# A small GpSimd memset added to the row-gather loop, with a scratch column for it in SBUF

A Trainium2 kernel in raw Bass, reviewed for correctness before it was run.

## The reference

~~~python
import numpy as np
import jax
import jax.numpy as jnp
def _softmax(x, axis=-1):
    return jax.nn.softmax(x, axis=axis)
def _gelu(x):
    return jax.nn.gelu(x, approximate=True)
def _silu(x):
    return jax.nn.silu(x)
def _sigmoid(x):
    return jax.nn.sigmoid(x)
def _layernorm(x, axis=-1, eps=1e-05):
    m = jnp.mean(x, axis=axis, keepdims=True)
    v = jnp.var(x, axis=axis, keepdims=True)
    return (x - m) / jnp.sqrt(v + eps)
def _scatter_add(tgt, idx, src, axis=0):
    return tgt.at[idx].add(src)
def _segment_sum(src, seg, n):
    return jax.ops.segment_sum(src, seg, n)
kernel_name = 'mk_gnn_preln_d2_gnn_r32_9a9099'
def setup_inputs(seed: int=0):
    np.random.seed(seed)
    _w = jnp.asarray
    def _rec_inputs():
        import jax
        import jax.numpy as jnp
        _gk = jax.random.key(seed)
        x = -0.0003713 + 1 * jax.random.normal(jax.random.fold_in(_gk, 1), (50000, 128), jnp.float32)
        _s = jax.random.randint(jax.random.fold_in(_gk, 2), (25000,), 0, 50000, jnp.int32)
        _d = jax.random.randint(jax.random.fold_in(_gk, 3), (25000,), 0, 50000, jnp.int32)
        _loop = jnp.arange(50000, dtype=jnp.int32)
        src = jnp.concatenate([_s, _d, _loop])
        dst = jnp.concatenate([_d, _s, _loop])
        _o = jnp.argsort(dst, stable=True)
        src = src[_o]
        dst = dst[_o]
        edge_attr_64 = -5.16925e-05 + 1.00005 * jax.random.normal(jax.random.fold_in(_gk, 11), (1650000, 64), jnp.float32)
        return (x, src, dst, edge_attr_64)
    x, src, dst, edge_attr_64 = _rec_inputs()
    def _L0_gnn_setup():
        import jax, jax.numpy as jnp
        import numpy as np
        N_NODES = 3125
        N_EDGES = 50000
        IN_CH = 128
        HID_CH = 128
        NEG_SLOPE = 0.01
        key = jax.random.key(seed)
        ks = jax.random.split(key, 8)
        scale_in = 1.0 / np.sqrt(IN_CH)
        scale_h = 1.0 / np.sqrt(HID_CH)
        return {'x': jax.random.normal(ks[0], (N_NODES, IN_CH), dtype=jnp.float32), 'edge_index': jax.random.randint(ks[1], (2, N_EDGES), 0, N_NODES, dtype=jnp.int64), 'Wl1': jax.random.normal(ks[2], (HID_CH, IN_CH), dtype=jnp.float32) * scale_in, 'bl1': jnp.zeros((HID_CH,), dtype=jnp.float32), 'Wr1': jax.random.normal(ks[3], (HID_CH, IN_CH), dtype=jnp.float32) * scale_in, 'Wlh': jax.random.normal(ks[4], (2, HID_CH, HID_CH), dtype=jnp.float32) * scale_h, 'blh': jnp.zeros((2, HID_CH), dtype=jnp.float32), 'Wrh': jax.random.normal(ks[5], (2, HID_CH, HID_CH), dtype=jnp.float32) * scale_h}
    _L0_gnn_all = _L0_gnn_setup()
    _L0_gnn_in = {k: v for k, v in _L0_gnn_all.items() if k in ('Wl1', 'bl1', 'Wr1', 'Wlh', 'blh', 'Wrh')}
    del _L0_gnn_all
    def _L1_gnn_setup():
        import jax, jax.numpy as jnp
        import numpy as np
        NEG_SLOPE = 0.2
        key = jax.random.key(seed)
        ks = jax.random.split(key, 10)
        N, E, D, ED = (3125, 50000, 128, 64)
        x = jax.random.normal(ks[0], (N, D), dtype=jnp.float32)
        edge_index = jax.random.randint(ks[1], (2, E), 0, N, dtype=jnp.int32)
        edge_attr = jax.random.normal(ks[2], (E, ED), dtype=jnp.float32)
        s = 1.0 / np.sqrt(D)
        W = jax.random.normal(ks[3], (D, D), dtype=jnp.float32) * s
        att_src = jax.random.normal(ks[4], (D,), dtype=jnp.float32) * s
        att_dst = jax.random.normal(ks[5], (D,), dtype=jnp.float32) * s
        bias = jnp.zeros((D,), dtype=jnp.float32)
        We = jax.random.normal(ks[6], (ED, D), dtype=jnp.float32) / np.sqrt(ED)
        be = jnp.zeros((D,), dtype=jnp.float32)
        return {'x': x, 'edge_index': edge_index, 'edge_attr': edge_attr, 'W': W, 'att_src': att_src, 'att_dst': att_dst, 'bias': bias, 'We': We, 'be': be}
    _L1_gnn_all = _L1_gnn_setup()
    _L1_gnn_in = {k: v for k, v in _L1_gnn_all.items() if k in ('W', 'att_src', 'att_dst', 'bias', 'We', 'be')}
    del _L1_gnn_all
    return {'x': x, 'src': src, 'dst': dst, 'edge_attr_64': edge_attr_64, 'L0_gnn_Wl1': _L0_gnn_in['Wl1'], 'L0_gnn_bl1': _L0_gnn_in['bl1'], 'L0_gnn_Wr1': _L0_gnn_in['Wr1'], 'L0_gnn_Wlh': _L0_gnn_in['Wlh'], 'L0_gnn_blh': _L0_gnn_in['blh'], 'L0_gnn_Wrh': _L0_gnn_in['Wrh'], 'L1_gnn_W': _L1_gnn_in['W'], 'L1_gnn_att_src': _L1_gnn_in['att_src'], 'L1_gnn_att_dst': _L1_gnn_in['att_dst'], 'L1_gnn_bias': _L1_gnn_in['bias'], 'L1_gnn_We': _L1_gnn_in['We'], 'L1_gnn_be': _L1_gnn_in['be']}
def reference(x, src, dst, edge_attr_64, L0_gnn_Wl1, L0_gnn_bl1, L0_gnn_Wr1, L0_gnn_Wlh, L0_gnn_blh, L0_gnn_Wrh, L1_gnn_W, L1_gnn_att_src, L1_gnn_att_dst, L1_gnn_bias, L1_gnn_We, L1_gnn_be):
    import jax
    import jax.numpy as jnp
    def _L0_gnn_ref(x, edge_index, Wl1, bl1, Wr1, Wlh, blh, Wrh):
        import jax, jax.numpy as jnp
        import numpy as np
        N_NODES = 3125
        N_EDGES = 50000
        IN_CH = 128
        HID_CH = 128
        NEG_SLOPE = 0.01
        N = x.shape[0]
        src = edge_index[0]
        dst = edge_index[1]
        deg = jax.ops.segment_sum(jnp.ones_like(dst, dtype=x.dtype), dst, num_segments=N)
        inv_deg = (1.0 / jnp.maximum(deg, 1.0))[:, None]
        def sage_conv(h, Wl, b, Wr):
            agg = jax.ops.segment_sum(h[src], dst, num_segments=N) * inv_deg
            return agg @ Wl.T + b + h @ Wr.T
        h = jax.nn.leaky_relu(sage_conv(x, Wl1, bl1, Wr1), NEG_SLOPE)
        for i in range(Wlh.shape[0]):
            h = jax.nn.leaky_relu(sage_conv(h, Wlh[i], blh[i], Wrh[i]), NEG_SLOPE)
        return h
    def _L1_gnn_ref(x, edge_index, edge_attr, W, att_src, att_dst, bias, We, be):
        import jax, jax.numpy as jnp
        import numpy as np
        NEG_SLOPE = 0.2
        N = x.shape[0]
        edge_feat = edge_attr @ We + be
        h = x @ W
        loop = jnp.arange(N, dtype=edge_index.dtype)
        src = jnp.concatenate([edge_index[0], loop])
        dst = jnp.concatenate([edge_index[1], loop])
        a_s = h @ att_src
        a_d = h @ att_dst
        e = jax.nn.leaky_relu(a_s[src] + a_d[dst], NEG_SLOPE)
        seg_max = jax.ops.segment_max(e, dst, num_segments=N)
        e = jnp.exp(e - seg_max[dst])
        denom = jax.ops.segment_sum(e, dst, num_segments=N)
        alpha = e / (denom[dst] + 1e-16)
        out = jax.ops.segment_sum(h[src] * alpha[:, None], dst, num_segments=N)
        return out + bias
    edge_index = jnp.stack([src, dst])
    h = jnp.maximum(_layernorm(x, axis=-1), 0.0)
    x = x + _L0_gnn_ref(h, edge_index, L0_gnn_Wl1, L0_gnn_bl1, L0_gnn_Wr1, L0_gnn_Wlh, L0_gnn_blh, L0_gnn_Wrh)
    h = jnp.maximum(_layernorm(x, axis=-1), 0.0)
    x = x + _L1_gnn_ref(h, edge_index, edge_attr_64, L1_gnn_W, L1_gnn_att_src, L1_gnn_att_dst, L1_gnn_bias, L1_gnn_We, L1_gnn_be)
    return x
_drawn_inputs = setup_inputs
def setup_inputs(seed=0):
    import zlib
    import numpy as np
    out = dict(_drawn_inputs(seed))
    spreads = {'L0_gnn_bl1': (0.0, 0.1),
     'L0_gnn_blh': (0.0, 0.1),
     'L1_gnn_bias': (0.0, 0.1),
     'L1_gnn_be': (0.0, 0.1)}
    factors = {'L1_gnn_att_dst': 3.175}
    for name, (base, spread) in spreads.items():
        noise = np.random.default_rng([zlib.crc32(name.encode()), seed]).standard_normal(out[name].shape)
        drawn = base * np.exp(spread * noise) if base else spread * noise
        out[name] = jnp.asarray(drawn.astype(out[name].dtype))
    for name, factor in factors.items():
        out[name] = (out[name] * factor).astype(out[name].dtype)
    return out
~~~

## The kernel before

This version passed the check below.

Parts that the change does not touch are left out, as marked.

~~~python
import concourse.bass as bass
from concourse import mybir
from contextlib import ExitStack
F32 = mybir.dt.float32
BF16 = mybir.dt.bfloat16
I32 = mybir.dt.int32
ALU = mybir.AluOpType
ACT = mybir.ActivationFunctionType
AX = mybir.AxisListType
P = 128
N = 50000
E = 100000
D = 128
TILE = 2 * P
NG = -(-N // TILE)
NPAD = NG * TILE
TAIL = N - (NG - 1) * TILE
BEYOND = 1 << 20
NW = 3
SG = 4
NSG = NG // SG
SW = 2 * SG + 1
WG = 16
GW = 2 * WG + 1
GROUPS = -(-NG // WG)
LAST_W = 2 * (NG - (GROUPS - 1) * WG) + 1
NWIN = (GROUPS - 1) * GW + LAST_W
GROUP_ROWS = WG // 2
RUN = 5 * P
FRONT = P
HWIN = 5
GJ = SG * TILE // P
GTAIL = N - (NSG - 1) * SG * TILE
GR = 7
GAHEAD = 5
LNR = 4
BEHIND = 2
MOVES = 8
MOVES_S = 9
HALF = NG // 2
UNROLL = 12
WRING = UNROLL // SG * SW
MRING = 2 * SW
RING = 4
DEEP = 12
GRING = UNROLL // SG
NRING = 6
OWN = 7
SOON = 6
EARLY = 2 * SOON + 1
NT = -(-N // P)
NE = -(-E // P)
TAIL_T = N - (NT - 1) * P
NAT_P, NAT = 125, 800
CW = 132
FAR = float(1 << 18)
NOWHERE = -1000.0
BIG = 2.0 ** 126
CUT = 2.0 ** 100
LAYERS = 3
EP = (E // (RUN + 1) + 2) * (RUN + 1)
# ... lines 62 to 99 left out
    return 0, TILE
def part_columns(k, w):
    n = 2 * k + w
    return (P, TILE) if n == 0 else (0, P) if n == SW - 1 else (0, TILE)
AT = {"rows": 3, "net": 27, "moves": 4, "flag": 30, "idx": 38}
def group_at(g):
    return g if g < GR else NSG - 1 if g == GR else g - 1
def wait(eng, sem, value):
    if not isinstance(value, int) or value > 0:
        eng.wait_ge(sem, value)
class Count:
    def __init__(self, sem):
        self.sem, self.base, self.per, self.i, self.n = sem, 0, 0, 0, 0
    def begin(self, per, i):
        self.per, self.i, self.n = per, i, 0
    def inc(self, instruction, by=1):
        instruction.then_inc(self.sem, by)
        self.n += by
    def now(self):
        return self.at(self.n)
    def at(self, n):
        return self.i * self.per + (self.base + n)
    def end(self, steps):
        assert self.n == self.per, (self.n, self.per)
        self.base += self.per * steps
def build(nc, x, src, dst, wl1, bl1, wr1, wlh, blh, wrh, w_gat, att_s, att_d, bias, out):
    ctx = ExitStack()
    with ctx:
        def sb(name, shape, dt=F32):
            return ctx.enter_context(nc.sbuf_tensor(name, shape, dt))
        def sem(name):
            return ctx.enter_context(nc.semaphore(name))
        tab = [nc.dram_tensor(f"tab{i}", [NPAD, D], F32).ap() for i in range(2)]
        turned = [nc.dram_tensor(f"turned{i}", [NG * P, TILE], F32).ap() for i in range(2)]
        inv_d = nc.dram_tensor("inv_d", [NG, TILE], F32).ap()
        packed = nc.dram_tensor("packed", [FRONT + NG * RUN + P], I32).ap()
        gen_h = nc.dram_tensor("gen_h", [NT * P, CW], F32).ap()
        gen_s = nc.dram_tensor("gen_s", [NT * P, CW], F32).ap()
        edges = [nc.dram_tensor(f"edges{i}", [EP], I32).ap() for i in range(2)]
        tab_c = nc.dram_tensor("tab_c", [NPAD, CW], F32).ap()
        x1_d = nc.dram_tensor("x1_d", [NPAD, D], F32).ap()
        ident = sb("ident", [P, P])
        ones = sb("ones", [P, P])
        iota_i = sb("iota_i", [P, RUN], I32)
        iota = sb("iota", [P, RUN])
        iota_b = sb("iota_b", [P, TILE], BF16)
        part_i = sb("part_i", [P, 2], I32)
        part = sb("part", [P, 2])
        thr = sb("thr", [P, 2])
        eps = sb("eps", [P, 1])
        w_raw = sb("w_raw", [P, 7, P])
        wcat = sb("wcat", [P, LAYERS, 2 * D])
        w_t = sb("w_t", [P, P])
        wg = sb("wg", [P, D + 2])
        att = sb("att", [P, 2])
        b_bc = sb("b_bc", [P, LAYERS + 1, D])
        b_col = sb("b_col", [P, LAYERS - 1])
        d_nat = sb("d_nat", [NAT_P, NAT], I32)
        d_nxt = sb("d_nxt", [NAT_P, NAT], I32)
        s_nat = sb("s_nat", [NAT_P, NAT], I32)
        cmp_n = sb("cmp_n", [NAT_P, NAT])
        cmp_m = sb("cmp_m", [NAT_P, NAT])
        first = sb("first", [NAT_P, P])
        pad = sb("pad", [2, (EP - E) // 2], I32)
        row_d = sb("row_d", [HALF, 2, NAT], I32)
        row_i = sb("row_i", [HALF, 2], I32)
        row_c = sb("row_c", [HALF, 2])
        in_row = sb("in_row", [HALF, 2])
        e_first = sb("e_first", [HALF, 2])
        start_i = sb("start_i", [HALF, 2], I32)
        run_s = sb("run_s", [HALF, 2, RUN + 1], I32)
        run_d = sb("run_d", [HALF, 2, RUN + 1], I32)
        own_w = sb("own_w", [P, DEEP * 2 * CW])
        cut_w = sb("cut_w", [P, WRING * P])
        drel = own_w[0:HALF, 0:2 * RUN].rearrange("p (q e) -> p q e", q=2)
        valid = own_w[0:HALF, 2 * RUN:4 * RUN].rearrange("p (q e) -> p q e", q=2)
        in_tile = cut_w[0:HALF, 0:2 * RUN].rearrange("p (q e) -> p q e", q=2)
        w_a = cut_w[0:HALF, 2 * RUN:4 * RUN].rearrange("p (q e) -> p q e", q=2)
        word = sb("word", [HALF, 2, RUN], I32)
        ends = sb("ends", [HALF, 2, RUN], I32)
        bit = sb("bit", [HALF, 2, RUN], I32)
        deg = sb("deg", [HALF, 2, TILE])
        base7 = sb("base7", [HALF, 7])
        n7 = sb("n7", [HALF, 7])
        off7 = sb("off7", [HALF, 7])
        slice_f = sb("slice_f", [HALF, 7])
        slice_i = sb("slice_i", [HALF, 7], I32)
        fill5 = sb("fill5", [HALF, HWIN])
        over5 = sb("over5", [HALF, HWIN])
        head = sb("head", [HALF, HWIN, P], I32)
        tail = sb("tail", [HALF, 2, P], I32)
        low_i = sb("low_i", [HALF, HWIN, P], I32)
        src_i = sb("src_i", [HALF, HWIN, P], I32)
        after = sb("after", [HALF, HWIN, P])
        is_tail = sb("is_tail", [HALF, 2, P], I32)
        filled = sb("filled", [HALF, HWIN, P])
        dst_f = sb("dst_f", [HALF, HWIN, P])
        src_f = sb("src_f", [HALF, HWIN, P])
        half_n = sb("half_n", [HALF, 4])
        over = sb("over", [HALF, 4])
        lead = sb("lead", [HALF, 5])
        zero4 = sb("zero4", [HALF, 4])
        nth_i = sb("nth_i", [HALF, 1], I32)
        later = sb("later", [HALF, GROUP_ROWS])
        came = sb("came", [HALF, 2])
        prev = sb("prev", [HALF, 3 * (GROUP_ROWS - 1)])
        carry = sb("carry", [HALF, 3])
        shift_m = sb("shift_m", [HALF, GROUP_ROWS - 1, HALF])
        stat = sb("stat", [P, 8])
        stat_sb = sb("stat_sb", [1, 8])
        flag_f = sb("flag_f", [1, 8])
        flag = sb("flag", [1, 1], I32)
        idx = sb("idx", [P, GROUPS * GW], I32)
        dcol = sb("dcol", [P, GROUPS * GW])
        rows = sb("rows", [P, WRING, CW])
        sage = sb("sage", [P, 8960])
        x_g = sage[:, 0:7168].rearrange("p (r e) -> p r e", r=GR)
        own_t = sage[:, 0:1792].rearrange("p (v e) -> p v e", v=OWN)
        inv_b = sage[:, 1792:2816].rearrange("p (r e) -> p r e", r=RING)
        agg_t = sage[:, 2816:3840].rearrange("p (r e) -> p r e", r=RING)
        new_t = sage[:, 3840:5632].rearrange("p (v e) -> p v e", v=OWN)
        new_h = sage[:, 5632:6656].rearrange("p (r j d) -> p r j d", r=RING, j=2)
        w_out = sage[:, 6656:8448].rearrange("p (v j d) -> p v j d", v=OWN, j=2)
        act = sage[:, 3840:4352].rearrange("p (b j d) -> p b j d", b=2, j=2)
        x1 = sage[:, 4352:5376].rearrange("p (r j d) -> p r j d", r=RING, j=2)
        x1b = sage[:, 1792:2816].rearrange("p (r j d) -> p r j d", r=RING, j=2)
        h_c = sage[:, 5888:6400].rearrange("p (b j d) -> p b j d", b=2, j=2)
        h_t = sage[:, 6400:6912].rearrange("p (b e) -> p b e", b=2)
        g_c = sage[:, 6912:7968].rearrange("p (r j c) -> p r j c", r=RING, j=2)
        xin = sb("xin", [P, RING, 2, D])
        mask = sb("mask", [P, MRING, TILE])
        bst = sb("bst", [P, 2, 6])
        mv = sb("mv", [P, 2, 2, 2])
        st_g = sb("st_g", [P, LNR, GJ, 6])
        half_d = sb("half_d", [P, LNR, GJ])
        half_s = sb("half_s", [P, LNR, GJ])
        half_m = sb("half_m", [P, LNR, GJ])
        st_f = sb("st_f", [P, EARLY, 6])
        mv_f = sb("mv_f", [P, EARLY, 2])
        std_f = sb("std_f", [P, EARLY])
        rstd_f = sb("rstd_f", [P, EARLY])
        nmr_f = sb("nmr_f", [P, EARLY])
        std_g = sb("std_g", [P, LNR, GJ])
        rstd_g = sb("rstd_g", [P, LNR, GJ])
        nmr_g = sb("nmr_g", [P, LNR, GJ])
        deg_n = sb("deg_n", [P, 4, HALF])
        inv_n = sb("inv_n", [P, 4, HALF])
        std = sb("std", [P, 2, 2])
        rstd = sb("rstd", [P, 2, 2])
        nmr = sb("nmr", [P, 2, 2])
        own_c = own_w[:, :].rearrange("p (r j c) -> p r j c", r=DEEP, j=2)
        cut = cut_w[:, :].bitcast(BF16).rearrange("p (w n) -> p w n", w=WRING)
        prob = sage[:, 0:4608].rearrange("p (w n) -> p w n", w=MRING)
        node_of = sage[:, 4608:6144].bitcast(BF16).rearrange("p (r e) -> p r e", r=NRING)
        x1c = sage[:, 6144:7680].rearrange("p (r j d) -> p r j d", r=NRING, j=2)
        res = sage[:, 7680:8704].rearrange("p (r j d) -> p r j d", r=RING, j=2)
        part_o = sage[:, 8704:8960].rearrange("p (j d) -> p j d", j=2)
        score = mask
        mx = sb("mx", [P, 2 * SG])
        top = sb("top", [P, 2 * SG])
        zs = sb("zs", [P, 2, 2 * SG])
        lead_s = sb("lead_s", [P, 2 * SG])
        adm = sb("adm", [P, 2 * SG, 2])
        adm_r = sb("adm_r", [P, 2 * SG, 2])
        adm_b = sb("adm_b", [P, 2 * SG, 2, 3], BF16)
        dself = sb("dself", [P, 2 * SG])
        pself = sb("pself", [P, 2 * SG])
        pself_2 = sb("pself_2", [P, GRING, 2 * SG])
        edge_v = sb("edge_v", [P, SW, 2])
        ez = sb("ez", [P, SW])
        el = sb("el", [P, SW])
        ed = sb("ed", [P, GRING, SW])
        dsum = sb("dsum", [P, 2])
        rden = sb("rden", [P, 2])
        spare = mask[:, :, :].rearrange("p r e -> p (r e)")
        low = spare[:, 0:128]
        se = sb("se", [P, 2], I32)
        g_row = spare[:, 128:260]
        g_dst = spare[:, 260:392]
        g_sum = spare[:, 392:524]
        g_new = spare[:, 524:656]
        g_node = spare[:, 656:788]
        g_init = spare[:, 2068:2332].rearrange("p (j c) -> p j c", j=2)
        df = sb("df", [P, 1])
        wide = spare[:, 788:916]
        same = spare[:, 916:1044]
        tmp = spare[:, 1044:1172]
        g1 = sb("g1", [P, 8])
        w_idx = sb("w_idx", [P, 1], I32)
        g_x = spare[:, 1172:1300]
        g_x1 = spare[:, 1300:1428]
        g_x1b = spare[:, 1428:1556]
        g_h = spare[:, 1556:1684]
        g_t = spare[:, 1684:1940]
        g_st = sb("g_st", [P, 6])
        g_mv = sb("g_mv", [P, 2])
        g_out = spare[:, 1940:2068]
        bank = [ctx.enter_context(nc.psum_tensor(f"bank{i}", [P, 512], F32)) for i in range(8)]
        ps_agg = [None, bank[0:2], bank[0:3]]
        ps_zz = [None, bank[3:5], bank[3:5]]
        ps_own = [bank[2], bank[5]]
        ps_deg = bank[2]
        ps_n = bank[6:8]
        ps_p = bank[5:8]
        ps_y = bank[0:4]
        ps_g = bank[4:6]
        ps_z = [bank[0], bank[1], bank[3]]
        ps_e = bank[2]
        ps_o = bank[4:8]
        def pair(bk, w=D, stride=D, at=0):
            return bk[:, 0:2 * stride].rearrange("p (j w) -> p j w", j=2)[:, :, at:at + w]
        names = ("const_g const_v prep_v prep_ld nat_ld src_ld nxt_ld wt_ld row_ld run_ld "
                 "wt_ps wt_cp first_ps idx_g ix_ps front_d net_v pk_st win_ld end_v deg_v inv_st "
                 "x_ld0 x_ld1 x_ld2 x_ld3 xg0 xg1 xg2 xg3 xg4 xg5 xg6 hg0 hg1 hg2 hg3 hg4 hg5 hg6 ol0 ol1 ol2 ol3 ol4 ol5 ol6 il0 il1 il2 il3 ot_done oc_a mask_done agg_done "
                 "sum_v t_v l_v y_v w_v z_a dn_ps dn_v n_cp sq0 sq1 sq2 sq3 sq4 sq5 sq6 ln_v ln_a rs_v nmr_v h_a tr_done ht_cp dense_done wg_done g_cp st0 st1 st2 "
                 "st3 x1_v x1b_v stx0 stx1 stx2 stx3 "
                 "one_v turn cl0 cl1 cl2 cl3 cl4 cl5 cl6 cl7 cl8 cl9 cl10 cl11 cx0 cx1 cx2 cx3 cx4 cx5 cut_v sc_a zm_done "
                 "mx_v mt_a fs_v pf_a br_done hs_v pr_a t1_v "
                 "pv_done res_v cd_v bn_v out0 out1 out2 out3 zrow flag_v flag_ps wg_cp flag_rdy "
                 "low_g edge_st prep_seq turn_v turn_s chain_v chain_ps shift_g").split()
        S = {n: sem(n) for n in names}
        general = [f"ge_{n}{k}" for k in range(LAYERS + 1) for n in ("ld", "rows", "st")]
        general += [f"gn_{n}{k}" for k in range(LAYERS + 2) for n in ("ld", "st")]
        main = [f"{n}{k}" for n, ring in (("ol", OWN), ("sq", OWN), ("il", RING), ("cl", RING)) for k in range(ring)]
        general += ["ge_v", "ge_a", "ge_m", "gn_v", "gn_a", "gn_m"]
        main += ["stx2", "stx3", "dn_v", "y_v", "w_v", "dn_ps"]
        S.update((n, S[of]) for n, of in zip(general, main, strict=True))
        row_ld = [sem(f"row_ld{q}") for q in range(DEEP)]
        def rows_there(eng, g, ph):
            eng.wait_ge(row_ld[g.q], 16 * ((ph - 1) * gathered(g.q, NG) + gathered(g.q, g.t + 1)))
        def own_there(eng, g, ph):
            if ph == 1:
                eng.wait_ge(S["oc_a"], g.t + 1)
            else:
                eng.wait_ge(S[f"ol{g.v}"], 16 * ((ph - 2) * (NG // OWN) + g.uses(OWN) + 1))
        block = ctx.enter_context(nc.Block())
        def pair_rows(a, t):
            return a[t * TILE:(t + 1) * TILE, :].rearrange("(p j) d -> p j d", j=2)
        def kept(ph, t, ring):
            return (ph - 1) * NG + max(t - ring + 1, 0)
        def of_node(a, t):
            u, q = t // 2, t % 2
            return [a[:, 2 * q + j, u:u + 1] for j in range(2)]
        def node_rows(a, t):
            return a[bass.ds(t * TILE, TILE), :].rearrange("(j p) d -> p j d", j=2)
        def sync_program(eng):
            eng.dma_start(d_nat[:, :], dst.rearrange("(p a) -> p a", a=NAT)).then_inc(S["nat_ld"], 16)
            eng.wait_ge(S["const_v"], 1)
            eng.dma_start(d_nxt[0:NAT_P - 1, :],
                          dst[1:1 + (NAT_P - 1) * NAT].rearrange("(p a) -> p a", a=NAT)).then_inc(S["nxt_ld"], 16)
            eng.dma_start(d_nxt[NAT_P - 1:NAT_P, 0:NAT - 1],
                          dst[1 + (NAT_P - 1) * NAT:E].rearrange("(p a) -> p a", p=1)).then_inc(S["nxt_ld"], 16)
            def load_g(g):
                n = GTAIL // GJ if group_at(g) == NSG - 1 else P
                at = group_at(g) * SG * TILE
                eng.dma_start(x_g[0:n, g % GR, :], x[at:at + n * GJ, :].rearrange("(p j) d -> p (j d)", j=GJ)
                              ).then_inc(S[f"xg{g % GR}"], 16)
            load_g(0)
            for a, to in zip((src, dst), edges):
                eng.dma_start(to[0:E].rearrange("(p a) -> p a", a=NAT), a.rearrange("(p a) -> p a", a=NAT)
                              ).then_inc(S["edge_st"], 16)
# ... lines 361 to 451 left out
                g = s.at(-3)
                if g.there:
                    wait(eng, S["res_v"], g.t - NRING + 1)
                    eng.dma_start(x1c[:, g.n, :, :], pair_rows(x1_d, g.t)).then_inc(S[f"cx{g.n}"], 16)
                o = s.at(-8)
                if o.there:
                    eng.wait_ge(S["res_v"], o.t + 1)
                    if o.last:
                        eng.dma_start(out[N - TAIL:N, :], res[0:TAIL, o.r, 0, :]).then_inc(S[f"out{o.r}"], 16)
                    else:
                        eng.dma_start(node_rows(out, o.t), res[:, o.r, :, :]).then_inc(S[f"out{o.r}"], 16)
            steps(eng, 8, phase_c)
            for r in range(RING):
                eng.wait_ge(S[f"out{r}"], 16 * NG // RING)
        def gpsimd_program(eng):
            g = S["const_g"]
            eng.memset(ident[:, :], 0.0).then_inc(g, 1)
            eng.iota(iota_i[:, :], pattern=[[1, RUN]], base=0, channel_multiplier=0).then_inc(g, 1)
            eng.iota(part_i[:, :], pattern=[[P, 2]], base=0, channel_multiplier=1).then_inc(g, 1)
            eng.wait_ge(g, 1)
            eng.affine_select(out=ident[:, :], in_=ident[:, :], compare_op=ALU.not_equal, fill=1.0,
                              base=0, pattern=[[-1, P]], channel_multiplier=1).then_inc(g, 1)
            eng.memset(shift_m[:, :, :], 0.0).then_inc(S["shift_g"], 1)
            eng.wait_ge(S["shift_g"], 1)
            for k in range(1, GROUP_ROWS):
                eng.affine_select(out=shift_m[:, k - 1, :], in_=shift_m[:, k - 1, :], compare_op=ALU.not_equal,
                                  fill=1.0, base=k, pattern=[[-1, HALF]], channel_multiplier=1).then_inc(S["shift_g"], 1)
            eng.memset(rows[:, :, :], 0.0).then_inc(S["zrow"], 1)
            eng.memset(low[:, :], 0.0).then_inc(S["low_g"], 1)
            eng.memset(g_row[:, :], 0.0).then_inc(S["low_g"], 1)
            eng.memset(g_dst[:, :], 0.0).then_inc(S["low_g"], 1)
            eng.memset(g_sum[:, :], 0.0).then_inc(S["low_g"], 1)
            eng.memset(g_new[:, :], 0.0).then_inc(S["low_g"], 1)
            eng.memset(g_node[:, :], 0.0).then_inc(S["low_g"], 1)
            eng.memset(g_x[:, :], 0.0).then_inc(S["low_g"], 1)
            eng.memset(g_init[:, :, :], 0.0).then_inc(S["low_g"], 1)
            eng.wait_ge(S["low_g"], 8)
            eng.affine_select(out=low[:, :], in_=low[:, :], compare_op=ALU.is_ge, fill=1.0,
                              base=0, pattern=[[1, P]], channel_multiplier=-1).then_inc(S["low_g"], 1)
            eng.memset(g_init[:, 1, D + 1:D + 2], -BIG).then_inc(S["low_g"], 1)
            eng.memset(g_node[:, D:D + 1], 1.0).then_inc(S["low_g"], 1)
            def moments(a, b):
                for g in range(a, b):
                    r = g % LNR
                    of = st_g[:, r, :, :]
                    d, t, m = half_d[:, r, :], half_s[:, r, :], half_m[:, r, :]
                    eng.wait_ge(S["bn_v"], g + 1)
                    wait(eng, S["nmr_v"], g - LNR + 1)
                    eng.tensor_tensor(d, of[:, :, 1], of[:, :, 4], ALU.subtract)
                    eng.tensor_tensor(m, of[:, :, 2], of[:, :, 5], ALU.add)
                    eng.tensor_tensor(t, of[:, :, 1], of[:, :, 4], ALU.add).then_inc(S["ln_v"], 1)
                    eng.wait_ge(S["ln_v"], 3 * g + 1)
                    eng.tensor_tensor(d, d, d, ALU.mult)
                    eng.tensor_scalar(m, m, 4.0 / D, None, ALU.mult).then_inc(S["ln_v"], 1)
                    eng.wait_ge(S["ln_v"], 3 * g + 2)
                    eng.tensor_tensor(m, m, d, ALU.add).then_inc(S["ln_v"], 1)
            eng.wait_ge(S["prep_v"], 1)
            for q in range(2):
                eng.indirect_dma_start(out=row_d[:, q, :], out_offset=None,
                                       in_=dst.rearrange("(p a) -> p a", a=NAT),
                                       in_offset=bass.IndirectOffsetOnAxis(ap=row_i[:, q:q + 1], axis=0)
                                       ).then_inc(S["row_ld"], 16)
            moments(0, AT["rows"])
            eng.wait_ge(S["prep_v"], 2)
            eng.wait_ge(S["edge_st"], 64)
            view = [a.rearrange("(p a) -> p a", a=RUN + 1) for a in edges]
            for q in range(2):
                for a, to in zip(view, (run_s, run_d)):
                    eng.indirect_dma_start(out=to[:, q, :], out_offset=None, in_=a,
                                           in_offset=bass.IndirectOffsetOnAxis(ap=start_i[:, q:q + 1], axis=1)
                                           ).then_inc(S["run_ld"], 16)
            moments(AT["rows"], AT["net"])
            eng.wait_ge(S["net_v"], 1)
            eng.wait_ge(S["front_d"], 32)
            eng.dma_start(packed[FRONT:FRONT + NG * RUN].rearrange("(u e) -> u e", u=HALF),
                          word[:, :, :].rearrange("u q e -> u (q e)")).then_inc(S["pk_st"], 16)
            moments(AT["net"], AT["net"] + 1)
            eng.wait_ge(S["pk_st"], 16)
            blocks = packed.rearrange("(p a) -> p a", a=P)
            to = [head[:, k, :] for k in range(4)] + [tail[:, 0, :], tail[:, 1, :], head[:, 4, :]]
            for k in range(7):
                eng.indirect_dma_start(out=to[k], out_offset=None, in_=blocks,
                                       in_offset=bass.IndirectOffsetOnAxis(ap=slice_i[:, k:k + 1], axis=1)
                                       ).then_inc(S["win_ld"], 16)
                if k % 3 == 2:
                    moments(AT["net"] + 1 + k // 3, AT["net"] + 2 + k // 3)
            eng.wait_ge(S["flag_rdy"], 1)
            ok = eng.value_load(flag[0:1, 0:1], min_val=0, max_val=1)
            with eng.If(ok):
                fast_gpsimd(eng, moments)
            with eng.Else():
                moments(AT["flag"], NSG)
                general_gpsimd(eng)
        def fast_gpsimd(eng, moments):
            moments(AT["flag"], AT["idx"])
            eng.wait_ge(S["zrow"], 1)
            eng.wait_ge(S["idx_g"], 1)
            group = AT["idx"]
            for t in range(SOON):
                s = Step(None, t)
                for w in s.new:
                    if group < NSG:
                        moments(group, group + 1)
                        group += 1
                    eng.indirect_dma_start(out=rows[:, s.win[w], 0:D], out_offset=None, in_=x,
                                           in_offset=bass.IndirectOffsetOnAxis(ap=idx[:, s.w + w:s.w + w + 1], axis=0)
                                           ).then_inc(row_ld[s.q], 16)
            for ph in range(1, LAYERS + 2):
                ka = (ph - 1) * NG
                if ph == 1:
                    for g in range(GR):
                        eng.wait_ge(S[f"hg{g}"], 16 * len(range(g, NSG, GR)))
                for r in range(RING):
                    wait(eng, S[f"st{r}"], 16 * ((ph - 1) * NG // RING))
                table = tab[(ph - 1) % 2] if ph <= LAYERS else tab_c
                width = D if ph <= LAYERS else CW
                def gathers(s):
                    if not s.there or (ph == 1 and s.t < SOON):
                        return
                    if ph <= LAYERS:
                        wait(eng, S["agg_done"], ka + s.t - DEEP + 1)
                    else:
                        wait(eng, S["pv_done"], s.t - DEEP + 1)
                    if s.i is not None:
                        eng.sem_inc(S["turn"], 1)
                    for w in s.new:
                        eng.indirect_dma_start(out=rows[:, s.win[w], 0:width], out_offset=None, in_=table,
                                               in_offset=bass.IndirectOffsetOnAxis(
                                                   ap=idx[:, s.w + w:s.w + w + 1], axis=0)
                                               ).then_inc(row_ld[s.q], 16)
                if ph == LAYERS + 1:
                    eng.wait_ge(S["agg_done"], LAYERS * NG)
                steps(eng, 0, gathers)
        def scalar_program(eng):
            def weights():
                for n in range(7):
                    eng.wait_ge(S["wt_ps"], n + 1)
                    to = wcat[:, n // 2, (n % 2) * D:(n % 2 + 1) * D] if n < 6 else w_t[:, :]
                    eng.activation(to, bank[n][:, 0:P], ACT.Copy).then_inc(S["wt_cp"], 1)
                eng.activation(wg[:, 0:D], w_raw[:, 6, :], ACT.Copy).then_inc(S["wt_cp"], 1)
                eng.wait_ge(S["wt_ps"], 8)
                eng.activation(wg[:, D:D + 2], bank[0][:, 0:2], ACT.Copy).then_inc(S["wg_cp"], 1)
            for g in range(NSG + 1):
                if g == GAHEAD:
                    weights()
                if g < NSG:
                    eng.wait_ge(S["ln_v"], 3 * (g + 1))
                    eng.activation(std_g[:, g % LNR, :], half_m[:, g % LNR, :], ACT.Sqrt, bias=eps[:, 0:1], scale=0.25
                                   ).then_inc(S["ln_a"], 1)
                o = g - 1
                if o >= 0:
                    eng.wait_ge(S["nmr_v"], o + 1)
                    for j in range(GJ):
                        a = eng.activation(x_g[:, o % GR, j * D:(j + 1) * D], x_g[:, o % GR, j * D:(j + 1) * D],
                                           ACT.Relu, bias=nmr_g[:, o % LNR, j:j + 1], scale=rstd_g[:, o % LNR, j:j + 1])
                    a.then_inc(S["h_a"], 1)
            eng.wait_ge(S["flag_rdy"], 1)
            ok = eng.value_load(flag[0:1, 0:1], min_val=0, max_val=1)
            with eng.If(ok):
                fast_scalar(eng)
            with eng.Else():
                general_scalar(eng)
        def fast_scalar(eng):
            def norm_scale(g, k):
                eng.wait_ge(S["ln_v"], 2 * NSG + 1 + k + 1)
                eng.activation(std[:, g.b, 0:2], mv[:, g.b, 0:2, 1], ACT.Sqrt, bias=eps[:, 0:1]
                               ).then_inc(S["ln_a"], 1)
            def norm(g, k, to, tile, at):
                eng.wait_ge(S["nmr_v"], 1 + k + 1)
                for j in range(2):
                    a = eng.activation(to[:, j, :], tile[:, at, j, :], ACT.Relu,
                                       bias=nmr[:, g.b, j:j + 1], scale=rstd[:, g.b, j:j + 1])
                a.then_inc(S["h_a"], 1)
            def store_t(o, ph):
                if ph == 1:
                    eng.wait_ge(S["l_v"], o.t + 1)
                    of = new_t[:, o.v, :]
                else:
                    eng.wait_ge(S["w_v"], o.t + 1)
                    of = w_out[:, o.v, :, :].rearrange("p j d -> p (j d)")
                eng.dma_start(turned[ph % 2][o.t * P:(o.t + 1) * P, :], of).then_inc(S[f"sq{o.v}"], 16)
            def store_h(o, ph):
                eng.wait_ge(S["n_cp"], (ph - 1) * NG + o.t + 1)
                to = pair_rows(tab[1], o.t) if ph == 1 else node_rows(tab[0], o.t)
                eng.dma_start(to, new_h[:, o.r, :, :]).then_inc(S[f"st{o.r}"], 16)
            eng.wait_ge(S["ln_v"], 3 * NSG + 1)
            eng.activation(std_f[:, :], mv_f[:, :, 1], ACT.Sqrt, bias=eps[:, 0:1]).then_inc(S["ln_a"], 1)
            eng.wait_ge(S["nmr_v"], NSG + 1)
            for t in range(SOON):
                s = Step(None, t)
                for w in s.new:
                    at = rows[:, s.win[w], 0:D]
                    m = eng.activation(at, at, ACT.Relu, bias=nmr_f[:, s.w + w:s.w + w + 1],
                                       scale=rstd_f[:, s.w + w:s.w + w + 1])
                m.then_inc(S["h_a"], 1)
            for ph in range(1, LAYERS):
                ka = (ph - 1) * NG
                def phase(s):
                    for o in ahead(s, 2):
                        if ph == 1 and o.there:
                            eng.wait_ge(S["ot_done"], o.t + 1)
                            wait(eng, S["dense_done"], o.t - OWN + 1)
                            eng.activation(own_t[:, o.v, :].rearrange("p (n j) -> p j n", j=2),
                                           pair(ps_own[o.b], D, D), ACT.Copy).then_inc(S["oc_a"], 1)
                    o = s.at(-4)
                    if o.there:
                        eng.wait_ge(S["dense_done"], ka + o.t + 1)
                        wait(eng, S["tr_done"], kept(ph, o.t, OWN))
                        if ph == 1:
                            wait(eng, S[f"sq{o.v}"], 16 * o.uses(OWN))
                        else:
                            wait(eng, S[f"sq{o.v}"], 16 * (NG // OWN))
                        eng.activation(new_t[:, o.v, :], ps_zz[ph][o.t % len(ps_zz[ph])][:, 0:TILE], ACT.Identity,
                                       bias=b_col[:, ph - 1:ph]).then_inc(S["z_a"], 1)
                    o = s.at(-8)
                    if o.there:
                        if ph == 1:
                            eng.wait_ge(S["tr_done"], o.t + 1)
                            wait(eng, S[f"st{o.r}"], 16 * o.uses(RING))
                            eng.activation(new_h[:, o.r, :, :], pair(ps_n[o.b], D, D), ACT.Copy).then_inc(S["n_cp"], 1)
                            store_t(o, ph)
                    if s.at(-9).there:
                        store_h(s.at(-9), ph)
                    if ph > 1 and s.at(-9).there:
                        store_t(s.at(-9), ph)
                steps(eng, 9, phase)
            ka = (LAYERS - 1) * NG
            for v in range(OWN):
                eng.wait_ge(S[f"sq{v}"], 16 * (LAYERS - 1) * (NG // OWN))
            for r in range(RING):
                eng.wait_ge(S[f"st{r}"], 16 * (LAYERS - 1) * (NG // RING))
            def phase_3(s):
                o = s.at(-1)
                if o.there:
                    eng.wait_ge(S["agg_done"], ka + o.t + 1)
                    wait(eng, S["x1_v"], o.t - 1)
                    eng.activation(act[:, o.b, :, :].rearrange("p j d -> p (j d)"), ps_y[o.t % len(ps_y)][:, 0:TILE],
                                   ACT.Copy).then_inc(S["z_a"], 1)
                o = s.at(-3)
                if o.there:
                    wait(eng, S["tr_done"], ka + o.t - 1)
                    norm(o, NSG + o.t, h_c[:, o.b, :, :], x1, o.r)
                if s.at(-2).there:
                    norm_scale(s.at(-2), NSG + s.t - 2)
                o = s.at(-5)
                if o.there:
                    eng.wait_ge(S["tr_done"], ka + o.t + 1)
                    wait(eng, S["wg_done"], o.t - 1)
                    eng.activation(h_t[:, o.b, :], ps_n[o.b][:, 0:TILE], ACT.Copy).then_inc(S["ht_cp"], 1)
                o = s.at(-7)
                if o.there:
                    eng.wait_ge(S["wg_done"], o.t + 1)
                    eng.wait_ge(S[f"st{o.r}"], 16 * ((LAYERS - 1) * (NG // RING) + o.uses(RING)))
                    eng.activation(g_c[:, o.r, :, 0:D + 2], pair(ps_g[o.b], D + 2, TILE), ACT.Copy
                                   ).then_inc(S["g_cp"], 1)
                o = s.at(-8)
                if o.there:
                    eng.wait_ge(S["g_cp"], o.t + 1)
                    eng.dma_start(node_rows(tab_c, o.t), g_c[:, o.r, :, :]).then_inc(S[f"st{o.r}"], 16)
            eng.wait_ge(S["one_v"], 1)
            steps(eng, 8, phase_3)
# ... lines 713 to 1383 left out
        NODE_V, NODE_M, NODE_A = (4, 5, 5, 12, 12), (0, 2, 2, 4, 0), (2, 1, 1, 4, 1)
# ... lines 1385 to 1671 left out
_INS = ['x', 'src', 'dst', 'L0_gnn_Wl1', 'L0_gnn_bl1', 'L0_gnn_Wr1', 'L0_gnn_Wlh', 'L0_gnn_blh', 'L0_gnn_Wrh',
        'L1_gnn_W', 'L1_gnn_att_src', 'L1_gnn_att_dst', 'L1_gnn_bias']
def kernel(**inputs):
# ... lines 1675 to 1680 left out
    for name in _INS:
        a = _np.ascontiguousarray(inputs[name])
        arrays[f"in_{name}"] = a
        args.append(nc.dram_tensor(f"in_{name}", a.shape, _mybir.dt.from_np(a.dtype), kind="ExternalInput").ap())
    args.append(nc.dram_tensor("out_0", (N, D), _mybir.dt.float32, kind="ExternalOutput").ap())
# ... lines 1686 to 1688 left out
~~~

## The change

The fast path issues one indirect gather per window from the GpSimd queue. The change puts a tiny GpSimd instruction, a memset of a one-column scratch tensor, behind each gather so that successive gathers are separated by engine work. The scratch is never read, so the results are meant to stay as they were. No semaphore count or gather operand is altered.

~~~diff
--- before.py
+++ after.py
@@ -226,8 +226,9 @@
         h_c = sage[:, 5888:6400].rearrange("p (b j d) -> p b j d", b=2, j=2)
         h_t = sage[:, 6400:6912].rearrange("p (b e) -> p b e", b=2)
         g_c = sage[:, 6912:7968].rearrange("p (r j c) -> p r j c", r=RING, j=2)
         xin = sb("xin", [P, RING, 2, D])
+        between = sb("between", [P, 1])
         mask = sb("mask", [P, MRING, TILE])
         bst = sb("bst", [P, 2, 6])
         mv = sb("mv", [P, 2, 2, 2])
         st_g = sb("st_g", [P, LNR, GJ, 6])
@@ -578,8 +579,9 @@
                         eng.indirect_dma_start(out=rows[:, s.win[w], 0:width], out_offset=None, in_=table,
                                                in_offset=bass.IndirectOffsetOnAxis(
                                                    ap=idx[:, s.w + w:s.w + w + 1], axis=0)
                                                ).then_inc(row_ld[s.q], 16)
+                        eng.memset(between[:, :], 0.0)
                 if ph == LAYERS + 1:
                     eng.wait_ge(S["agg_done"], LAYERS * NG)
                 steps(eng, 0, gathers)
         def scalar_program(eng):
~~~

## The check

The check is the build for the chip, then a run in the instruction-level simulator with its race detector on. The run must end, and the outputs must be finite and agree with the reference within bounds. The ways it can end:

A. it passes
B. a data race: two accesses to the same memory (SBUF, PSUM or DRAM) that nothing orders, a PSUM bank conflict among them
C. a semaphore race: a wait that different increments can meet, or an increment or clear that is not ordered with a wait and can change what the wait sees
D. deadlock or hang: instructions wait on each other for ever, whether the build finds the cycle, the simulator stops, or the run times out
E. NaN or inf turns up in an output or on the way
F. wrong values: finite, but they differ from the reference by more than the check allows
G. a read of memory that was never written or still holds another tile's data, or an access out of bounds
H. the build refuses the kernel: no space, an operand or instruction that the hardware rules do not allow, or a check of the builder such as low-precision accumulation
I. the chip stops the program with an error

## The review, before the run

The change adds `between = sb("between", [P, 1])` and, inside `gathers`, one `eng.memset(between[:, :], 0.0)` after each `indirect_dma_start`. Everything else in the version that passed is untouched.

**Space.** Summing the per-partition sizes of the `sb` tensors shown gives about 50,400 four-byte words, or roughly 201.6 KB. The Trainium skill's SBUF page leaves about 208 KiB (212,992 bytes) after the descriptor scratch. The new tensor adds 4 bytes, or a little more with padding, so it fits. Later tensors may move, but they stay aligned to their element sizes.

**Operand rules.** A GpSimd memset of an SBUF fp32 tile `[128, 1]` is legal. It touches no PSUM.

**Semaphores.** The memset carries no `then_inc`, so no count changes. `row_ld[s.q]` still gets 16 per gather, `turn` is still raised once per step under `if s.i is not None`, and the waits on `agg_done`, `pv_done` and `st*` are the same. No wait depends on the memset, so no new cycle can form. GpSimd only becomes slower, and consumers still wait on `row_ld`.

**Values.** `between` is a tensor of its own, not a view of `sage`, `mask` or `own_w`. Nothing reads it, so it cannot put NaN, stale bytes or a wrong number into an output. The gathers' sources, `idx` columns and `rows` slots are unchanged.

**Control flow.** Early gathers of phase 1 return before the loop (`ph == 1 and s.t < SOON`), so the memset follows exactly the gathers issued here. The general path has no memset of this kind.

**Order of the memsets among themselves.** This is the one real exposure. All the memsets write the same 128 × 4 bytes.
- Within a step, the sequence for two entries of `s.new` is gather, memset, gather, memset, with no wait between the two writes.
- Across steps, the waits are on `agg_done` or `pv_done`. The first memset raises no semaphore, so neither wait can show that it has completed, as no later GpSimd compute instruction in the loop raises one either.
- At a phase boundary, `st{r}` likewise comes from DMA stores and says nothing about the memset.
- The intervening `indirect_dma_start` raises `row_ld` when its data lands, and GpSimd does not wait on it here.

No semaphore edge therefore joins any memset to the next one. Only program order on one engine does.

On silicon this looks harmless. The GPSIMD page says core k serves its own 16 partitions of every instruction and takes the next one after its share, so the same core rewrites the same zero. The question is whether the race detector accepts program order.

The rest of the kernel gives same-engine order through semaphores wherever it is visible. `moments` waits on `ln_v` between GpSimd operations on the same partitions: `eng.wait_ge(S["ln_v"], 3 * g + 1)` precedes `eng.tensor_tensor(d, d, d, ALU.mult)`.

More to the point, the overlapping writes `eng.memset(g_init[:, 1, D + 1:D + 2], -BIG)` and `eng.memset(g_node[:, D:D + 1], 1.0)` come after `eng.wait_ge(S["low_g"], 8)`. The eighth increment belongs to the full `g_init` memset. That is a pure write-after-write on GpSimd, and it is ordered by a semaphore.

Other reused buffers shown (`h_c`, `h_t`, `new_t`, `std_g`) get their write-after-write order through a consumer's semaphore. `between` has no consumer, so it is the only visible buffer rewritten without an edge.

A detector that counts a write as finished only once a semaphore has been observed would report the second memset against the first. It would do so at the first step of the gather loop with two windows, or at the next step. A detector that exempts same-engine write-after-write would let it through, and nothing else would then fail.

**Least trusted place:** the repeated `eng.memset(between[:, :], 0.0)` with neither `then_inc` nor wait.

Chances: A 0.45, B 0.50, C 0.01, D 0.01, E 0.00, F 0.01, G 0.01, H 0.01, I 0.00.

Forecast: B

## The result

The version failed with a data race.

~~~text
RaceCondition: Single-core race (core 0)
WRITE(between) without proper synchronization with prior op WRITE(between) which is Pool instruction #352, but this WRITE is only synchronized with Pool instructions through #347.
Prior Instruction I-5044 :  PL Memset out=[dt.float32@between_set:[[1, 128], [1, 1]]] mode=Const constant=0 
Current Instruction I-5048 :  PL Memset out=[dt.float32@between_set:[[1, 128], [1, 1]]] mode=Const constant=0 
~~~

## The repair

A later version passed the same check. Against the failing version:

~~~diff
--- before.py
+++ after.py
@@ -221,19 +221,19 @@
         new_h = sage[:, 5632:6656].rearrange("p (r j d) -> p r j d", r=RING, j=2)
         w_out = sage[:, 6656:8448].rearrange("p (v j d) -> p v j d", v=OWN, j=2)
         act = sage[:, 3840:4352].rearrange("p (b j d) -> p b j d", b=2, j=2)
         x1 = sage[:, 4352:5376].rearrange("p (r j d) -> p r j d", r=RING, j=2)
         x1b = sage[:, 1792:2816].rearrange("p (r j d) -> p r j d", r=RING, j=2)
         h_c = sage[:, 5888:6400].rearrange("p (b j d) -> p b j d", b=2, j=2)
         h_t = sage[:, 6400:6912].rearrange("p (b e) -> p b e", b=2)
         g_c = sage[:, 6912:7968].rearrange("p (r j c) -> p r j c", r=RING, j=2)
         xin = sb("xin", [P, RING, 2, D])
-        between = sb("between", [P, 1])
+        between = sb("between", [P, (LAYERS + 1) * NWIN])
         mask = sb("mask", [P, MRING, TILE])
         bst = sb("bst", [P, 2, 6])
         mv = sb("mv", [P, 2, 2, 2])
         st_g = sb("st_g", [P, LNR, GJ, 6])
         half_d = sb("half_d", [P, LNR, GJ])
         half_s = sb("half_s", [P, LNR, GJ])
         half_m = sb("half_m", [P, LNR, GJ])
         st_f = sb("st_f", [P, EARLY, 6])
         mv_f = sb("mv_f", [P, EARLY, 2])
@@ -574,19 +574,20 @@
                     else:
                         wait(eng, S["pv_done"], s.t - DEEP + 1)
                     if s.i is not None:
                         eng.sem_inc(S["turn"], 1)
                     for w in s.new:
                         eng.indirect_dma_start(out=rows[:, s.win[w], 0:width], out_offset=None, in_=table,
                                                in_offset=bass.IndirectOffsetOnAxis(
                                                    ap=idx[:, s.w + w:s.w + w + 1], axis=0)
                                                ).then_inc(row_ld[s.q], 16)
-                        eng.memset(between[:, :], 0.0)
+                        at = (ph - 1) * NWIN + s.w + w
+                        eng.memset(between[:, at:at + 1], 0.0)
                 if ph == LAYERS + 1:
                     eng.wait_ge(S["agg_done"], LAYERS * NG)
                 steps(eng, 0, gathers)
         def scalar_program(eng):
             def weights():
                 for n in range(7):
                     eng.wait_ge(S["wt_ps"], n + 1)
                     to = wcat[:, n // 2, (n % 2) * D:(n % 2 + 1) * D] if n < 6 else w_t[:, :]
                     eng.activation(to, bank[n][:, 0:P], ACT.Copy).then_inc(S["wt_cp"], 1)
~~~

## Which parts matter

Each of these was run through the same check:

- only the part of the repair at lines 230 to 230 (from `between = sb("between", [P, 1])`) of the failing version: failed with a data race, as before
- only the part of the repair at lines 583 to 583 (from `eng.memset(between[:, :], 0.0)`) of the failing version: was refused by the build ("IndexError: slice (Some(13), Some(14), None) for dimension 1 is out of range [0, 1] for [128, 1] /   line 542, in gpsimd_program: fast_gpsimd(eng, moments) /   line 587, in fast_gpsimd: steps(eng, 0, gathers)")

## Why

**The fault.** `between` is one column per partition, and every trip of `for w in s.new:` in `gathers` writes all of it with `eng.memset(between[:, :], 0.0)`. That memset has no `then_inc`, and in the lines shown GpSimd waits on nothing that follows from it. Program order on the Pool queue is all that is seen to stand between one memset and the next. The race detector does not accept Pool's program order for these two overlapping writes, so it reports WRITE against WRITE on `between`, both from Pool.

**Where it first happens.** In phase 1, `gathers` returns early for `s.t < SOON`, so step 6 is the first step to write `between`. The early code gathers `EARLY = 2 * SOON + 1`, which is 13 windows, numbered 0 to 12. The first window in the loop is therefore 13. The partial run agrees: its first slice out of range is 13 to 14.

At step 6 the wait on `agg_done` has value 0 + 6 - 12 + 1 = -5, and the helper `wait` skips values that are not positive. The `st` waits have value 0 in phase 1 and are skipped too. Only the `hg` waits remain.

**The numbers in the message.** `AT["idx"]` is 38 and `NSG` is 49, so the early loop runs 11 `moments` groups, one before each of windows 0 to 10. After the last `moments` instruction come the gathers of windows 10, 11 and 12, then the gather of window 13, then its memset. That is five Pool instructions later, which matches the step from #347 to #352.

The `hg` waits then plausibly cover Pool up to that last `moments` instruction, by way of `ln_v` and the ScalarE normalisation. This fits if waits are not counted as Pool instructions. The stores that raise `hg` and the body of `Step` are in lines left out, so it is inference. On this reading I-5044 is the first memset and I-5048 the next. Whatever the exact trip, a prior memset at #352 lies beyond #347.

**The repair.** It gives each gather a column of its own: `at = (ph - 1) * NWIN + s.w + w`. `NG` is 196 and `GROUPS` is 13. `LAST_W` is 2 * 4 + 1 = 9, and `NWIN` is 12 * 33 + 9 = 405. Four phases need 1620 columns, so the last index is 3 * 405 + 404 = 1619. The cost is 6480 bytes per partition.

No two memsets then write the same bytes, provided that a phase gathers each window once. No ordering is added and none is needed. This removes the conflict itself; it does not hide it from the check.

**Which lines matter.** Both parts are needed. Widening `between` alone still races, because the memset still covers `between[:, :]`. Indexing alone is refused by the build, because column 13 lies outside a tensor of one column. The repair has no other lines.

**Not settled.** A semaphore on the memset, waited on before the next one, should also order the writes (not run). Nothing above shows whether the memset between gathers is of any use.

## On a chip

Probably only the checker objects. By the Trainium skill's GPSIMD page, core k serves partitions 16k to 16k+15 of every Pool instruction and takes the next instruction after finishing its own share, so the same core writes the same zero again, and the code never reads `between`. This rests on that page and the code; no chip run is shown.

## The review in hindsight

The forecast was right, and the cause was the one it named as the least trusted place. What decided it was the observation that "The first memset raises no semaphore, so neither wait can show that it has completed", together with the precedent of `eng.wait_ge(S["low_g"], 8)`, where the passing kernel orders a pure write-after-write on GpSimd.

It left A at 0.45 because it did not settle whether the detector exempts one engine's program order. The passing code offered a strong hint but no proof.

It also left the first trip uncounted. With `DEEP = 12` and `SOON = 6`, the `agg_done` value at step 6 is -5, so that wait is skipped altogether. That would have shown that not even an indirect edge through `agg_done` existed at the first writes.

## What to carry to other kernels

When an instruction is added for pacing or spacing, treat its dummy output as a real buffer. In hand-synchronised code, look for a semaphore edge (or, within one engine, an explicit drain) between two writes to the same bytes off TensorE, even when both are on GpSimd and even when nothing reads the result: here the check reported a race for want of one. Either order the writes or give each one its own bytes, and then change the allocation and the index together: here each half alone failed the check.
